# A change to a kernel

A Trainium2 kernel in raw Bass. Each change is traced through the code before it is run; then its result is given, and at the end why.

## The inputs

From the reference program:

~~~python
kernel_name = 'mk_xattn_seq_d1_seqx_r2_432b35'
~~~

The reference program's inputs, by name, type and shape:

~~~text
x: float32 [16, 256, 512]
ctx_1024: float32 [16, 256, 512]
fside_BxSx2_0: float32 [16, 256, 2]
fside_BxS2x2_0: float32 [16, 256, 2]
mask_BxS2_bf1: bool [16, 256]
L0_xattn_q_norm_g: float32 [512]
L0_xattn_q_norm_b: float32 [512]
L0_xattn_kv_norm_g: float32 [512]
L0_xattn_kv_norm_b: float32 [512]
L0_xattn_in_proj_w: float32 [1536, 512]
L0_xattn_in_proj_b: float32 [1536]
L0_xattn_out_proj_w: float32 [512, 512]
L0_xattn_out_proj_b: float32 [512]
L0_xattn_spatial_scale: float32 [16]
L0_xattn_spatial_offset: float32 [16]
L0_xattn_mlp_norm_g: float32 [512]
L0_xattn_mlp_norm_b: float32 [512]
L0_xattn_mlp_w1: float32 [2048, 512]
L0_xattn_mlp_b1: float32 [2048]
L0_xattn_mlp_w2: float32 [512, 2048]
L0_xattn_mlp_b2: float32 [512]
~~~

## The kernel

This version passes the check below. Parts that the changes do not touch are left out, as marked.

~~~python
import itertools
import math
from contextlib import ExitStack
import concourse.bass as bass
from concourse import mybir
F32 = mybir.dt.float32
F16 = mybir.dt.float16
BF16 = mybir.dt.bfloat16
U8 = mybir.dt.uint8
ALU = mybir.AluOpType
ACT = mybir.ActivationFunctionType
AX = mybir.AxisListType
P = 128
LN_EPS = 1e-05
TINY = 1e-20
HI, LO = 0, 1
# ... lines 17 to 21 left out
P_SCALE = 2.0 ** 14
class Gate:
    def __init__(self, engine):
        self.engine, self.reached = engine, {}
    def wait_ge(self, sem, value):
        if value > self.reached.get(id(sem), 0):
            self.reached[id(sem)] = value
            self.engine.wait_ge(sem, value)
def due(slot, first, every, count):
    k, rest = divmod(slot - first, every)
    return (k,) if rest == 0 and 0 <= k < count else ()
def build_block(nc, x, ctx, tok_xy, q_xy, mask, w_qkv, w_o, w_1, w_2, cols, b_o, b_2, sp_scale, sp_offset, out, w2_dram):
    B, L, D = x.shape
    T = ctx.shape[1]
    H = sp_scale.shape[1]
    HD = D // H
    FF = w_1.shape[1]
    KT = D // P
    LC, TC = L // P, T // P
    HG, HPG = H // 4, 4
    MT = FF // P
    N_ITEMS = B * H
    N_HG = B * HG
    N_TILES = B * LC
    SCORE_SCALE = float(HD) ** -0.5
    assert (B, L, T, D, HD, KT, HG, MT) == (16, 256, 256, 512, 32, 4, 4, 16)
    es = ExitStack()
    with es:
        ARENA, ARENA_END = 16512, 229344
        at, top = {}, [ARENA]
        def sb(name, shape, dt, off=None):
            size = mybir.dt.size(dt)
            for n in shape[1:]:
                size *= n
            if off is None:
                off = top[0]
                top[0] += (size + 31) // 32 * 32
                assert top[0] <= ARENA_END, (name, top[0])
            at[name] = off
# ... lines 61 to 66 stand in the diff
        half = sb("half", [P, 2, 4], F32)
        stats = sb("stats", [P, 6, 6], F32)
        mean_var = sb("mean_var", [P, 6, 2], F32)
        var_eps = sb("var_eps", [P, 6], F32)
        rstd = sb("rstd", [P, 6], F32)
        neg_max = sb("neg_max", [P, SOFT_RING, LC], F32)
        shift = sb("shift", [P, 6], F32)
# ... lines 74 to 79 stand in the diff
        hid_scale = sb("hid_scale", [P, 4], F32)
        bias_qkv = sb("bias_qkv", [P, 3 * KT], F32)
        bias_1 = sb("bias_1", [P, MT], F32)
        b_o_sb = sb("b_o", [P, D], F32)
        b_2_sb = sb("b_2", [P, D], F32)
# ... lines 85 to 91 left out
        w_2_last = sb("w_2_last", [P, CH, 2, D], F16, at["xT"])
        qk_parts = sb("qk_parts", [P, 3, 3, L], F16)
        stack = sb("stack", [P, STACK_RING, HPG, 2, L], F16)
        soft = sb("soft", [P, SOFT_RING, LC, T], F32)
        p_nat = sb("p_nat", [P, NAT_RING, 2, LC, T], F16)
# ... lines 97 to 103 stand in the diff
        dist = sb("dist", [P, DIST_RING, LC, T], F32)
        attnT = sb("attnT", [P, 2, HG, L], F16)
        x1 = sb("x1", [P, X1_RING, D], F32)
        opening = [at["x1"] + (X1_RING - 1) * D * 4]
        def early(name, shape, dt):
            off = opening[0]
            opening[0] += (math.prod(shape[1:]) * mybir.dt.size(dt) + 31) // 32 * 32
            assert opening[0] <= at["x1"] + X1_RING * D * 4
# ... lines 112 to 126 left out
        ident = early("ident", [P, P], F32)
        diag_out = early("diag_out", [P, P], F32)
        h_nat = sb("h_nat", [P, 2, 2, D], F16)
        tok_rows = sb("tok_rows", [P, 2, T], F32, at["h_nat"])
        hT = sb("hT", [P, 2, 2, 2 * KT, P], F16)
        u = sb("u", [P, U_RING, CH, L], F32)
        hid = sb("hid", [P, HID_RING, CH, 2, L], F16)
        w_stage = [sb(f"w_stage{i}", [P, KT, D], F32, at["w_1"] + i * KT * D * 4) for i in range(4)]
# ... lines 135 to 152 left out
        ps_pv = bank("ps_pv")
# ... lines 154 to 156 left out
        ps_down = [bank("ps_down0"), bank("ps_down1")]
        def sem(name):
            return es.enter_context(nc.semaphore(name))
        def sems(name, count):
            return [sem(f"{name}{i}") for i in range(count)]
        DMA = 16
        G_Q, B_Q, G_KV, B_KV, B_IN, G_M, B_M, B_1 = 0, 4, 8, 12, 16, 28, 32, 36
        SEC_Q, SEC_K, SEC_V, SEC_O = range(4)
        ITEM, GROUP, BATCH = 1, HPG, H
        W1, W2 = range(2)
        N_CHUNKS = MT // CH
        FIRST = 2 * H
        FIRST_HG = FIRST // HPG
        RUN = 2 * HPG
        N_RUNS, FIRST_RUNS = N_ITEMS // RUN, FIRST // RUN
        ATTEND = RUN + 4
        ATTEND_WHOLE = (9, 12, 16, 20, 26, 28, 32, 36)
        FIRST_TILES = 2 * LC
        SPLIT = N_ITEMS - FIRST
        def n_split(i):
            return i - FIRST + 1
        TWO_BANKS = N_ITEMS - 6
        def score_bank(i):
            return ps_qk if i >= TWO_BANKS and i % 2 else ps_s
        def n_summed(k):
            return k - FIRST // 2 + 1
# ... lines 183 to 185 left out
        LAST_CHUNK = B * N_CHUNKS - 1
        LAST_STEP = N_STEPS - CH
        HALF = D // 2
        FIRST_SLOT, LAST_SLOT = -32, DOWN + N_STEPS + 5
        s_cols, s_small, s_bo, s_b2, s_mask, s_id = [sem(n) for n in ("s_cols", "s_small", "s_bo", "s_b2", "s_mask", "s_id")]
        s_raw, s_st, s_ag, s_ve, s_rs, s_ap = sems("s_raw", 4), sem("s_st"), sem("s_ag"), sem("s_ve"), sem("s_rs"), sem("s_ap")
        s_xhi, s_xlo, s_xt = sem("s_xhi"), sem("s_xlo"), sems("s_xt", 4)
        s_qk, s_qkhi, s_qklo, s_stack = sem("s_qk"), sem("s_qkhi"), sem("s_qklo"), sems("s_stack", STACK_RING)
        s_v, s_vhi, s_vlo = sem("s_v"), sem("s_vhi"), sem("s_vlo")
        s_xy_second = sem("s_xy_second")
# ... lines 196 to 202 stand in the diff
        s_hhi, s_hlo, s_ht = sem("s_hhi"), sem("s_hlo"), sems("s_ht", 2)
        s_m1, s_u, s_gelu, s_hidhi, s_hidlo, s_m2, s_out = [
            sem(n) for n in ("s_m1", "s_u", "s_gelu", "s_hidhi", "s_hidlo", "s_m2", "s_out")]
        s_w2, s_store = sems("s_w2_", W2_RING), sems("s_store", X1_RING)
        s_w2l, s_last = sem("s_w2l"), sem("s_last")
        s_w, s_wk, s_wq, s_wc = sems("s_w", 2), sems("s_wk", KT), sems("s_wq", KT), [sems(f"s_wc{i}_", 2) for i in range(C_STAGES)]
        s_colsq, s_colsum, s_tot, s_mix, s_n2, s_pow, s_gs, s_cst = [
            sem(n) for n in ("s_colsq", "s_colsum", "s_tot", "s_mix", "s_n2", "s_pow", "s_gs", "s_cst")]
        s_whi, s_wlo, s_w2st, s_invw, s_wh = sem("s_whi"), sem("s_wlo"), sems("s_w2st", W2_RING), sem("s_invw"), sem("s_wh")
        s_mkept, s_tv, s_brow, s_bcol, s_brow_o, s_bo_all = sem("s_mkept"), sem("s_tv"), sem("s_brow"), sem("s_bcol"), sem("s_brow_o"), sem("s_bo_all")
        s_row, s_bturn = sem("s_row"), sem("s_bturn")
        s_wpart = {1: sem("s_wpart_k"), 0: sem("s_wpart_q")}
        s_fhi, s_rhi, s_xhi0, s_head0 = sem("s_fhi"), sem("s_rhi"), sem("s_xhi0"), sem("s_head0")
        s_gram, s_spread, s_top = sem("s_gram"), sem("s_spread"), sem("s_top")
# ... lines 217 to 224 left out
        GRAM = (-31, -29, -4, -1, 1, 4, 8, 12, 16, 19, 22, 25)
        DIAGONAL = (-28, -25, -3, 0, 2, 5, 9, 13, 17, 20, 23, 26)
        TOTAL = (-30, -28, -3, 0, 2, 5, 9, 13, 17, 20, 23, 26)
        NORM = (-27, -24, -2, 1, 3, 6, 10, 14, 18, 21, 24, 27)
        GAIN = (-26, -22, 0, 2, 4, 7, 11, 15, 19, 22, 25, 28)
# ... lines 230 to 237 stand in the diff
            first = 2 * run % HG
            return slice(first, first + 2)
        def run_bank():
            return ps_pv[:].rearrange("p (g l) -> p g l", g=2)
        def n_hi(w, k):
# ... lines 243 to 245 left out
        def n_half(b, tt):
            return 2 * b + tt + 1
# ... lines 248 to 251 left out
        def n_stack(G):
            return DMA * (HPG * (G // STACK_RING + 1) + G // HG + 1 - (0 if G % STACK_RING else 2))
# ... lines 254 to 257 left out
        def n_pt(i):
            return DMA * (i // PT_RING - (FIRST - 1 - i % PT_RING) // PT_RING)
        QK_PROJ = -7
        V_PROJ, O_PROJ, H_APPLY = (0, 4), (22, 23), (24, 25)
        def of_batch(slot, steady):
            for tt in range(LC):
# ... lines 264 to 274 left out
        for slot in range(FIRST_SLOT, LAST_SLOT):
# ... lines 276 to 293 left out
        ROWS = 32 * (KT - 1) + 1
# ... lines 295 to 300 left out
        def of_tensor(w):
# ... lines 302 to 377 left out
        def half_chunk(part):
            return slice(part * CH // 2, (part + 1) * CH // 2)
        last_banks = (ps_down[1], ps_vo)
        def sync_program(engine):
# ... lines 382 to 385 left out
            def load_coordinates(b):
                gate.wait_ge(s_sq, 4 * b)
                gate.wait_ge(s_ht[0], DMA * (b - 2))
                e.dma_start(tok_rows[:], tok_xy[b:b + 1].to_broadcast([P, 2, T])).then_inc(s_xy, DMA)
            def stack_copies(G):
                b, ring = G // HG, G % STACK_RING
# ... lines 392 to 394 left out
                for j in range(HPG):
                    src = qk_parts[32 * j:32 * j + 32, :, G % 2:G % 2 + 2, :].rearrange("p r w l -> p r (w l)")
                    dst = stack[0:96, ring, j, :, :].rearrange("p w l -> p (w l)")
                    e.dma_start(dst, src).then_inc(s_head0 if G == 0 and j == 0 else s_stack[ring], DMA)
                if b > 0 and G % HG < STACK_RING:
                    mask_copy(G)
            def mask_copy(G):
                b, ring = G // HG, G % STACK_RING
                gate.wait_ge(*((s_mkept, DMA) if b else (s_mrow, 2)))
                src = (mask_kept if b else mask_row)[b:b + 1, :].rearrange("p (o t) -> p o t", o=1).to_broadcast([1, HPG, T])
# ... lines 405 to 411 stand in the diff
            def keep_mask():
                gate.wait_ge(s_mrow, 2)
                e.dma_start(mask_kept, mask_row[:]).then_inc(s_mkept, DMA)
            def x_turn(b, n):
# ... lines 416 to 418 left out
                else:
                    gate.wait_ge(s_qk, n_qk(4 * (b - 1) + 3, 0))
                    gate.wait_ge(s_v, n_half(b - 1, 1))
                e.dma_start_transpose(xT_of(b, n // 2)[:, n % 2, :, :], x_parts(b, n).rearrange("p w d -> p (w d)")).then_inc(s_xt[n], DMA)
            def h_turn(b, tt):
                gate.wait_ge(s_hlo, n_half(b, tt))
                gate.wait_ge(s_m1, MT * (b - 1))
                gate.wait_ge(s_wlo, n_piece(4, 1))
                if b == 1:
                    for ring in range(2):
                        gate.wait_ge(s_w2st[ring], n_made((MT - 1 - ring) // W2_RING * W2_RING + ring))
                e.dma_start_transpose(hT[:, b % 2, tt, :, :], h_nat[:, tt, :, :].rearrange("p w d -> p (w d)")).then_inc(s_ht[tt], DMA)
            def load_residual(t):
                ring = t % X1_RING
# ... lines 433 to 438 left out
                if t == KT + 1:
                    gate.wait_ge(s_turn, FIRST)
                    gate.wait_ge(s_gs, GS_ALL)
                    gate.wait_ge(s_wlo, n_piece(2 * N_CHUNKS - 1, KT - 1))
                gate.wait_ge(s_store[ring], DMA * (t // X1_RING))
                e.dma_start(x1[:, ring, :], x_rows[t]).then_inc(s_res[ring], DMA)
            def load_w2(s):
                ring = s % W2_RING
# ... lines 447 to 449 left out
                e.dma_start(w2_stage(s), w2_dram[s % MT]).then_inc(s_w2[ring], DMA)
# ... lines 451 to 455 left out
            def store_last():
                for part in range(2):
                    gate.wait_ge(s_out, N_TILES + part)
                    mine = slice(part * HALF, (part + 1) * HALF)
                    e.dma_start(out_rows[N_TILES - 1][:, mine], x1[:, (N_TILES - 1) % X1_RING, mine]).then_inc(s_store[(N_TILES - 1) % X1_RING], DMA)
# ... lines 461 to 477 left out
            def load_small():
                e.dma_start(scale_neg[:], sp_scale.to_broadcast([P, H])).then_inc(s_small, DMA)
                e.dma_start(offset_sb[:], sp_offset.to_broadcast([P, H])).then_inc(s_small, DMA)
# ... lines 481 to 483 left out
            def load_out_bias():
                e.dma_start(b_o_sb[:], b_o.to_broadcast([P, D])).then_inc(s_bo, DMA)
            def load_mlp_bias():
                e.dma_start(b_2_sb[:], b_2.to_broadcast([P, D])).then_inc(s_b2, DMA)
# ... lines 488 to 542 left out
        def tensor_program(engine):
            e, gate = engine, Gate(engine)
            def weight_bias(sec, pieces=range(KT)):
# ... lines 546 to 549 left out
                for k in pieces:
# ... lines 551 to 554 left out
                    for q in range(KT):
                        mm = e.matmul(ps_bias[sec][32 * q:32 * q + 1, 0:P], cols_sb[:, b_ln + k:b_ln + k + 1], w_stage[sec][:, k, q * P:(q + 1) * P],
# ... lines 557 to 563 left out
            def turn_bias_1():
                gate.wait_ge(s_row, ROW_1)
                for c in range(N_CHUNKS):
                    mm = e.transpose(bias_turned(ps_bias_1, c), rows_1[0:ROWS, c * P:(c + 1) * P], ident[0:ROWS, 0:ROWS])
                mm.then_inc(s_bturn)
            def w1_bias(c, k):
                gate.wait_ge(s_wc[STAGE_OF[c]][k // 2], n_staged(c))
                for q in range(KT):
                    mm = e.matmul(ps_bias_1[32 * q:32 * q + 1, c * P:(c + 1) * P], cols_sb[:, B_M + k:B_M + k + 1], staged(c, k)[:, q * P:(q + 1) * P],
# ... lines 573 to 575 left out
            def value_bias_out(pieces):
                gate.wait_ge(s_bcol, BIAS_V)
                gate.wait_ge(s_w[1], DMA)
                for k in pieces:
                    mm = e.matmul(ps_pv[:], bias_v[:, k, :], w_stage[SEC_O][:, k, :], start=(k == 0), stop=(k == KT - 1))
# ... lines 581 to 593 left out
            def mix_spread():
                gate.wait_ge(s_mix, 4)
                gate.wait_ge(s_id, ID_EYE)
                for n in range(3):
                    mm = e.matmul(spread_of[:, n * P:(n + 1) * P], mix[:, n:n + 1].to_broadcast([P, P]), ident[:], start=True, stop=True)
                mm.then_inc(s_spread)
# ... lines 600 to 606 left out
            def gram(w):
                gate.wait_ge(s_n2, w)
                gate.wait_ge(s_wh, w)
                for k in range(KT):
                    landed(w, k)
                    rows = upper_halves(w, k)
                    for q in range(KT):
                        block = rows[:, q * P:(q + 1) * P]
                        mm = e.matmul(gram_of(w), block, block, start=(k == 0 and q == 0), stop=(k == KT - 1 and q == KT - 1))
                mm.then_inc(s_gram)
            def qk_project():
                for G in range(N_HG):
                    b, hg = divmod(G, HG)
                    for which, sec in ((0, SEC_K), (1, SEC_Q)):
# ... lines 621 to 626 left out
                        for k in range(KT):
                            if G == 0:
                                gate.wait_ge(s_wpart[sec], k + 1)
                            for wp, xp in PASSES:
                                last = (k, wp, xp) == (KT - 1,) + PASSES[-1]
                                mm = e.matmul(qk_of(G, which)[0], w_sec[sec][:, wp, k, hg * P:(hg + 1) * P],
                                              xT_of(b, which)[:, :, xp * KT + k, :], start=(k, wp, xp) == (0, 0, 0), stop=last)
                                if last:
                                    mm.then_inc(s_qk)
                                yield
            def vo_project():
                for use in vo_uses:
# ... lines 639 to 642 left out
                    else:
                        gate.wait_ge(s_alo, 2 * b + 2)
# ... lines 645 to 647 left out
                    for k in range(KT):
                        for xp, wp in PASSES:
                            first, last = (k, xp, wp) == (0, 0, 0), (k, xp, wp) == (KT - 1,) + PASSES[-1]
                            if kind == "v":
                                mm = e.matmul(bank[:], xT_of(b, 0)[:, tt, xp * KT + k, :],
                                              w_sec[SEC_V][:, wp, k, :], start=first, stop=last)
                            else:
                                mm = e.matmul(bank[:], attnT[:, xp, k, tt * P:(tt + 1) * P],
                                              w_sec[SEC_O][:, wp, k, :], start=first, stop=last)
                            if last:
                                mm.then_inc(s_v if kind == "v" else s_o)
                            yield
            def scores(i):
                ring, j = (i // 4) % STACK_RING, i % 4
                query = query_side(i // 4)
                gate.wait_ge(*((s_head0, 2 * DMA) if i == 0 else (s_stack[ring], n_stack(i // 4))))
# ... lines 664 to 669 left out
                bank = score_bank(i)
                for lc in range(LC):
                    mm = e.matmul(bank[:, lc * T:(lc + 1) * T], stack[0:97, ring, j, query, lc * P:(lc + 1) * P],
                                  stack[0:97, ring, j, 1 - query, :], start=True, stop=True)
                mm.then_inc(s_score)
# ... lines 675 to 699 stand in the diff
                for i in range(RUN * run, RUN * run + RUN):
                    gate.wait_ge(s_pt[i % PT_RING], n_pt(i))
                gate.wait_ge(*v_ready(b, 1))
                gate.wait_ge(s_alo, run)
                gate.wait_ge(s_x1, 2 * b)
                rounds = [(tc, pp, vp) for tc in range(TC) for pp, vp in PASSES]
                for g in range(2):
                    for n, (tc, pp, vp) in enumerate(rounds):
                        for j in range(HPG):
                            i = RUN * run + HPG * g + j
                            mm = e.matmul(ps_pv[32 * j:32 * j + 32, g * L:(g + 1) * L], v_parts[:, b % 2, tc, vp, i % H * HD:(i % H + 1) * HD],
                                          pT[:, i % PT_RING, pp * LC * TC + tc:(pp + 1) * LC * TC:TC, :],
                                          start=(n == 0), stop=(n == len(rounds) - 1))
                mm.then_inc(s_pv)
            def mlp_up(s):
                b, m = divmod(s, MT)
                for tt in range(LC):
# ... lines 717 to 721 left out
                for k in range(KT):
                    for wp, xp in PASSES:
                        mm = e.matmul(ps_up[s % 2][:, 0:L], w_1_sb[:, wp, k, m * P:(m + 1) * P], hT[:, b % 2, :, xp * KT + k, :],
                                      start=(k, wp, xp) == (0, 0, 0), stop=(k, wp, xp) == (KT - 1,) + PASSES[-1])
                mm.then_inc(s_m1)
            def mlp_down(s):
# ... lines 728 to 731 left out
                gate.wait_ge(s_whole, FIRST)
                gate.wait_ge(s_wh, N_W)
                for tt in range(LC):
                    if m == 0:
                        gate.wait_ge(s_out, 2 * (b - 1) + tt + 1)
                    for hp, wp in PASSES:
                        left, first, last = hid[:, chunk % HID_RING, i, hp, tt * P:(tt + 1) * P], (m, hp, wp) == (0,) + PASSES[0], (m, hp, wp) == (MT - 1,) + PASSES[-1]
                        if 2 * b + tt == N_TILES - 1:
                            for part in range(2):
                                mm = e.matmul(last_banks[part][:, 0:HALF], left, w_2_sb[:, s % W2_RING, wp, part * HALF:(part + 1) * HALF], start=first, stop=last)
                        else:
                            mm = e.matmul(ps_down[tt][:], left, w_2_sb[:, s % W2_RING, wp, :], start=first, stop=last)
                mm.then_inc(s_m2)
            def mlp_down_last():
                gate.wait_ge(s_w2l, CH * DMA)
                for bank, tt, at_col in ((ps_down[0][:], 0, slice(0, D)), (last_banks[0][:, 0:HALF], 1, slice(0, HALF)), (last_banks[1][:, 0:HALF], 1, slice(HALF, D))):
                    for i in range(CH):
                        gate.wait_ge(s_hidlo, LAST_CHUNK + 1 + 2 * i // CH)
                        for hp, wp in PASSES:
                            mm = e.matmul(bank, hid[:, LAST_CHUNK % HID_RING, i, hp, tt * P:(tt + 1) * P], w_2_last[:, i, wp, at_col],
                                          start=False, stop=(i, hp, wp) == (CH - 1,) + PASSES[-1])
                    mm.then_inc(s_last)
# ... lines 754 to 768 left out
            for slot in range(FIRST_SLOT, LAST_SLOT + 1):
# ... lines 770 to 811 left out
                for step in due(slot, 1, ITEM, MT):
# ... lines 813 to 817 left out
                    o_left = 2 * STEPS if list(of_batch(slot, O_PROJ))[0][1] == 0 else o_left
                vo_done = min(O_FILL if o_left else VO_FILL, vo_ready)
                o_left = max(0, o_left - O_FILL)
                for _ in range(vo_done):
# ... lines 822 to 827 stand in the diff
                    if slot == ATTEND + RUN * run + (1 if run == N_RUNS - 1 else 0):
                        attend(run)
                for i in due(slot, UP, ITEM, N_ITEMS - 1 - UP):
                    scores(UP + 1 + i)
                if 3 <= slot < DOWN and slot not in (UP - 1, UP + 1):
                    taken = 1 + (2 if due(slot, 3, ITEM, FIRST) else 0) + (5 if slot in ATTEND_WHOLE else 0) + (6 if slot % 2 else 0) + (6 if slot >= UP else 0)
                    taken += vo_done + (1 if due(slot, 1, ITEM, MT) else 0) + (5 if slot in GRAM else 0)
                    taken += 4 * len(VALUE_BIAS.get(slot, ()))
                    gate.wait_ge(s_bcol, BIAS_Q)
                    gate.wait_ge(s_whole, min(slot - 3, FIRST))
                    keep_busy(ps_down[slot % 2], max(0, SLOT_STEPS - taken))
# ... lines 839 to 842 left out
        def scalar_program(engine):
# ... lines 844 to 847 left out
            def bias_row(sec):
# ... lines 849 to 851 left out
                e.activation(row_of(sec)[0:ROWS, :], bias_rows(ps_bias[sec]), ACT.Copy).then_inc(s_row)
            def bias_rows_1():
# ... lines 854 to 856 left out
                e.activation(rows_1[0:ROWS, :], ps_bias_1[0:ROWS, :], ACT.Copy).then_inc(s_row)
            def weight_hi(sec, pieces):
                gate.wait_ge(s_gs, GAINED_Q if sec == SEC_Q else GS[AT[sec]])
                for k in pieces:
                    scale = factor[:, 2:3] if sec == SEC_O else gain[:, sec, k:k + 1]
                    e.activation(w_sec[sec][:, HI, k, :], w_stage[sec][:, k, :], ACT.Copy, scale=scale).then_inc(s_whi)
            def w1_hi(c, k):
# ... lines 864 to 866 left out
                e.activation(w_1_sb[:, HI, k, c * D:(c + 1) * D], staged(c, k), ACT.Copy, scale=gain_1[:, c, k:k + 1]).then_inc(s_whi)
            def w2_hi(s):
# ... lines 869 to 872 left out
                e.activation(w_2_made[s % W2_RING][:, HI, :], staged(N_CHUNKS + c, m), ACT.Copy, scale=w_2_scale[:, c:c + 1]).then_inc(s_whi)
            def v_hi(b, tt):
                gate.wait_ge(s_v, n_half(b, tt))
                if b < 2:
                    e.activation(v_whole[:, b, tt, :], ps_vo[:], ACT.Copy).then_inc(s_vhi)
                    return
                gate.wait_ge(s_pv, attended(H * (b - 1) - 1))
                e.activation(v_parts[:, b % 2, tt, HI, :], ps_vo[:], ACT.Copy).then_inc(s_vhi)
            def qk_hi(G, which):
# ... lines 882 to 888 left out
                src, hi, _ = qk_of(G, which)
                twice = src.rearrange("p (o l) -> p o l", o=1).to_broadcast([P, 2, L])
                e.activation(hi, twice, ACT.Identity, bias=qk_bias(G, which)).then_inc(s_qkhi)
            def exps(i):
                ring = i % SOFT_RING
                gate.wait_ge(s_inv, min((i - SOFT_RING) // 2 + 1, FIRST // 2))
                gate.wait_ge(s_one, n_summed((i - SOFT_RING) // 2))
                for lc in range(LC):
                    gate.wait_ge(s_max, 2 * i + lc + 1)
                    e.activation(soft[:, ring, lc, :], soft[:, ring, lc, :], ACT.Exp, scale=-1.0, bias=neg_max[:, ring, lc:lc + 1],
                                 accum_out=row_sum[:, ring, lc:lc + 1]).then_inc(s_exp)
            def scaled_sums(k):
                pair_of = slice(2 * k % SOFT_RING, 2 * k % SOFT_RING + 2)
                gate.wait_ge(s_exp, 4 * k + 4)
                gate.wait_ge(s_inv, k - SOFT_RING // 2 + 1)
# ... lines 904 to 915 stand in the diff
            def weight_hi_first(sec):
                gate.wait_ge(s_gs, GAINED_Q if sec == SEC_Q else GS[AT[sec]])
                for k in range(KT):
                    e.activation(w_sec[sec][:, HI, k, 0:P], w_stage[sec][:, k, 0:P], ACT.Copy, scale=gain[:, sec, k:k + 1]).then_inc(s_fhi)
            def dist_square(b, c):
# ... lines 921 to 926 left out
                for lc in range(LC):
                    dst = (dist[:, b % DIST_RING, lc, :], sq_of(b)[:, lc, :])[c]
                    col = (b * LC + lc) * 2 + c
                    e.activation(dst, tok_of(b)[:, c, :], ACT.Square, bias=q_neg[:, col:col + 1]).then_inc(s_sq)
            def load_second():
                e.dma_start(tok_second[:], tok_xy[1:2].to_broadcast([P, 2, T])).then_inc(s_xy_second, DMA)
# ... lines 933 to 936 left out
            def up_out(s):
# ... lines 938 to 943 left out
                e.activation(u[:, chunk % U_RING, i, :], ps_up[s % 2][:, 0:L], ACT.Identity, scale=up_scale[:, chunk % N_CHUNKS:chunk % N_CHUNKS + 1],
# ... lines 945 to 949 left out
            def mlp_gelu_last(part):
                gate.wait_ge(s_u, CH * LAST_CHUNK + (part + 1) * CH // 2)
                tile = u[:, LAST_CHUNK % U_RING, half_chunk(part), :]
                e.activation(tile, tile, ACT.Gelu).then_inc(s_gelu)
            for slot in range(FIRST_SLOT, LAST_SLOT + 1):
# ... lines 955 to 959 left out
                for k in due(slot, 2 + FIRST, 2, SPLIT // 2):
                    scaled_sums(FIRST // 2 + k)
                for which in range(2):
                    for G in qk_at(slot, QK_PROJ + 2 * which + 1):
                        if not 0 <= slot < UP:
                            qk_hi(G, which)
# ... lines 966 to 971 stand in the diff
                    exps(i)
                for which in range(2):
                    for G in qk_at(slot, QK_PROJ + 2 * which + 1):
                        if 0 <= slot < UP:
                            qk_hi(G, which)
                for run in due(slot, ATTEND + 1, RUN, N_RUNS):
                    if slot < UP:
                        attn_hi(run)
                for s in steps_at(slot, UP, 1, N_STEPS):
                    up_out(s)
                for tt in range(TC):
# ... lines 983 to 992 left out
                for half_of in due(slot, 0, ITEM, 2):
                    weight_hi(SEC_V, range(2 * half_of, 2 * half_of + 2))
                for half_of in due(slot, 2, ITEM, 2):
# ... lines 996 to 998 left out
                if slot == -6:
                    dist_square(1, 0)
                if slot == -4:
                    dist_square(1, 1)
                    dist_sqrt(0)
                if slot == -1:
                    dist_sqrt(1)
                for c in range(2):
                    if slot == -25:
                        dist_square(0, c)
                    for b in after_first(slot, -1 + c):
                        dist_square(b, c)
                for step in due(slot, 4, ITEM, MT):
                    w1_hi(*divmod(step, KT))
                for s in due(slot, 20, ITEM, MT):
# ... lines 1014 to 1016 left out
                for part in due(slot, UP + CH * LAST_CHUNK + 2, CH // 2, 2):
                    mlp_gelu_last(part)
                for b in after_first(slot, 9):
                    dist_sqrt(b)
        def vector_program(engine):
# ... lines 1022 to 1040 left out
            def square_norm(w):
                gate.wait_ge(s_tot, w + 2)
                mine, square = norm2[:, w:w + 1], ps_tot[:, of_tensor(w)]
                if w in BIASED:
                    bias = {AT[s]: s for s in (SEC_K, SEC_Q, SEC_V)}.get(w, 5 + w - AT_W1)
                    gate.wait_ge(s_mix, 4)
                    e.tensor_scalar(mine, square, bias_d[:, bias:bias + 1], TINY, ALU.add, ALU.max).then_inc(s_n2)
                else:
                    e.tensor_scalar(mine, square, TINY, None, ALU.max).then_inc(s_n2)
            def gains(w):
                gate.wait_ge(s_pow, w + 1)
                mine, my_inv = norm[:, w:w + 1], inv[:, w:w + 1]
                e.reciprocal(my_inv, mine).then_inc(s_invw)
# ... lines 1054 to 1086 left out
            def hidden_scales():
                gate.wait_ge(s_pow, N_W + 1)
                e.reciprocal(inv[:, N_W:N_W + 1], norm[:, N_W:N_W + 1]).then_inc(s_invw)
# ... lines 1090 to 1099 left out
            def bias_column(sec):
                part = slice(sec * KT, (sec + 1) * KT)
# ... lines 1102 to 1105 left out
                e.tensor_scalar(bias_qkv[:, part], bias_qkv[:, part], b_scale[:, sec:sec + 1], None, ALU.mult).then_inc(s_bcol)
            def bias_v_spread():
                gate.wait_ge(s_bturn, ROW_V)
                part = slice(SEC_V * KT, (SEC_V + 1) * KT)
# ... lines 1110 to 1112 left out
                e.tensor_copy(bias_v[:], bias_qkv[:, part].rearrange("p (k o) -> p k o", o=1).to_broadcast([P, KT, P])).then_inc(s_bcol)
            def bias_out():
                gate.wait_ge(s_brow_o, 1)
                gate.wait_ge(s_bo, DMA)
                e.tensor_tensor(b_o_sb[:], ps_pv[:], b_o_sb[:], ALU.add).then_inc(s_bo_all)
# ... lines 1118 to 1121 left out
            def weight_lo_first(sec, pieces):
                for k in pieces:
                    gate.wait_ge(s_fhi, KT * AT[sec] + k + 1)
                    e.scalar_tensor_tensor(out=w_sec[sec][:, LO, k, 0:P], in0=w_stage[sec][:, k, 0:P], scalar=gain[:, sec, k:k + 1],
                                           in1=w_sec[sec][:, HI, k, 0:P], op0=ALU.mult, op1=ALU.subtract).then_inc(s_wpart[sec])
# ... lines 1127 to 1133 left out
            def weight_lo(sec, pieces):
                for k in pieces:
                    gate.wait_ge(s_whi, n_hi(AT[sec], k))
                    scale = factor[:, 2:3] if sec == SEC_O else gain[:, sec, k:k + 1]
# ... lines 1138 to 1141 left out
            def w1_lo(c, k):
# ... lines 1143 to 1146 left out
                e.scalar_tensor_tensor(out=w_1_sb[:, LO, k, c * D:(c + 1) * D], in0=staged(c, k), scalar=gain_1[:, c, k:k + 1],
                                       in1=w_1_sb[:, HI, k, c * D:(c + 1) * D], op0=ALU.mult, op1=ALU.subtract).then_inc(s_wlo)
            def w2_lo(s):
                c, m = divmod(s, CH)
                gate.wait_ge(s_whi, n_hi(AT_W2, s))
                e.scalar_tensor_tensor(out=w_2_made[s % W2_RING][:, LO, :], in0=staged(N_CHUNKS + c, m), scalar=w_2_scale[:, c:c + 1],
                                       in1=w_2_made[s % W2_RING][:, HI, :], op0=ALU.mult, op1=ALU.subtract).then_inc(s_wlo)
# ... lines 1154 to 1171 left out
            def x_lo(b, n):
                gate.wait_ge(*((s_xhi, n_tile(b - 1, n)) if b else (s_xhi0, n + 1)))
                e.tensor_tensor(x_parts(b, n)[:, LO, :], raw[:, n, :], x_parts(b, n)[:, HI, :], ALU.subtract).then_inc(s_xlo)
            def h_lo(b, tt):
                gate.wait_ge(s_hhi, n_half(b, tt))
                e.tensor_tensor(h_nat[:, tt, LO, :], x1_n[:], h_nat[:, tt, HI, :], ALU.subtract).then_inc(s_hlo)
            def v_lo(b, tt):
                hi, lo = [v_parts[:, b % 2, tt, part, :] for part in (HI, LO)]
                gate.wait_ge(s_vhi, n_half(b, tt))
                e.tensor_tensor(lo, ps_vo[:], hi, ALU.subtract).then_inc(s_vlo)
            def qk_lo(G, which):
                gate.wait_ge(s_qkhi, n_qk(G, which))
                src, hi, lo = qk_of(G, which)
                e.scalar_tensor_tensor(out=lo, in0=src, scalar=qk_bias(G, which), in1=hi[:, 0, :], op0=ALU.add, op1=ALU.subtract).then_inc(s_qklo)
            def score_max(i):
                ring = i % SOFT_RING
                gate.wait_ge(s_score, i + 1)
                gate.wait_ge(s_bias, i + 1)
                gate.wait_ge(s_exp, 2 * (i - SOFT_RING) + 2)
                gate.wait_ge(s_gs, GS[AT[SEC_Q]])
                for lc in range(LC):
                    e.tensor_tensor_reduce(soft[:, ring, lc, :], score_bank(i)[:, lc * T:(lc + 1) * T], soft[:, ring, lc, :], factor[:, 0:1],
# ... lines 1194 to 1203 stand in the diff
                e.reciprocal(row_inv[:, pair_of, :], row_one[:, pair_of, :]).then_inc(s_inv)
            def p_lo(i):
                nat, ring = i % NAT_RING, i % SOFT_RING
                gate.wait_ge(s_phi, n_split(i))
                for lc in range(LC):
# ... lines 1209 to 1218 stand in the diff
                gate.wait_ge(s_o, t + 1)
                gate.wait_ge(s_xbo, t + 1)
                gate.wait_ge(s_gs, GS[AT[SEC_O]])
                e.scalar_tensor_tensor(out=tile, in0=vo_bank(("o", b, tt))[:], scalar=factor[:, 3:4], in1=tile, op0=ALU.mult, op1=ALU.add).then_inc(s_x1)
            def h_stats(b, tt):
                t = 2 * b + tt
                gate.wait_ge(s_x1, t + 1)
# ... lines 1226 to 1234 left out
            def hid_lo(chunk):
                gate.wait_ge(s_hidhi, chunk + 1)
                e.scalar_tensor_tensor(out=hid[:, chunk % HID_RING, :, LO, :], in0=u[:, chunk % U_RING, :, :], scalar=hid_scale[:, chunk % N_CHUNKS:chunk % N_CHUNKS + 1],
                                       in1=hid[:, chunk % HID_RING, :, HI, :], op0=ALU.mult, op1=ALU.subtract).then_inc(s_hidlo)
            def hid_lo_last(part):
                gate.wait_ge(s_hidhi, LAST_CHUNK + 1 + part)
                mine = half_chunk(part)
                at_scale = LAST_CHUNK % N_CHUNKS
                e.scalar_tensor_tensor(out=hid[:, LAST_CHUNK % HID_RING, mine, LO, :], in0=u[:, LAST_CHUNK % U_RING, mine, :], scalar=hid_scale[:, at_scale:at_scale + 1],
                                       in1=hid[:, LAST_CHUNK % HID_RING, mine, HI, :], op0=ALU.mult, op1=ALU.subtract).then_inc(s_hidlo)
            def mlp_out_last():
                gate.wait_ge(s_xb2, N_TILES)
                for n, (bank, t, at_col) in enumerate(((ps_down[0][:], N_TILES - 2, slice(0, D)), (last_banks[0][:, 0:HALF], N_TILES - 1, slice(0, HALF)),
                                                       (last_banks[1][:, 0:HALF], N_TILES - 1, slice(HALF, D)))):
# ... lines 1249 to 1251 left out
            def mlp_out(t):
                tile = x1[:, t % X1_RING, :]
                gate.wait_ge(s_m2, MT * (t // 2 + 1))
                gate.wait_ge(s_xb2, t + 1)
                e.scalar_tensor_tensor(out=tile, in0=ps_down[t % 2][:], scalar=factor[:, 4:5], in1=tile, op0=ALU.mult, op1=ALU.add).then_inc(s_out)
            for slot in range(FIRST_SLOT, LAST_SLOT + 1):
                if slot == -31:
# ... lines 1259 to 1264 stand in the diff
                for k in due(slot, 2, 2, N_ITEMS // 2):
                    inverse(k)
                for s in due(slot, 21, ITEM, MT):
                    if slot in W2_FIRST:
                        w2_lo(s)
# ... lines 1270 to 1353 left out
        def gpsimd_program(engine):
# ... lines 1355 to 1378 left out
            def x_hi(b, n):
# ... lines 1380 to 1386 left out
                e.tensor_scalar(x_parts(b, n)[:, HI, :], raw[:, n, :], 1.0, 1.0, ALU.mult, ALU.mult).then_inc(s_xhi)
            def weight_hi_rest(sec, pieces):
                gate.wait_ge(s_gs, GAINED_Q)
                gate.wait_ge(s_wpart[SEC_Q], KT)
                for k in pieces:
                    e.tensor_scalar(w_sec[sec][:, HI, k, P:D], w_stage[sec][:, k, P:D], gain[:, sec, k:k + 1], 1.0, ALU.mult, ALU.mult).then_inc(s_rhi)
            def h_hi(b, tt):
                gate.wait_ge(s_hap, n_half(b, tt))
                gate.wait_ge(s_ht[tt], DMA * b)
                if tt == 1:
                    gate.wait_ge(s_bturn, ROW_Q)
                e.tensor_scalar(h_nat[:, tt, HI, :], x1_n[:], 1.0, 1.0, ALU.mult, ALU.mult).then_inc(s_hhi)
            def dist_sum(b):
# ... lines 1400 to 1411 stand in the diff
                gate.wait_ge(s_wlo, n_piece(2 * N_CHUNKS - 1, min(i - FIRST, KT - 1)))
                if i - NAT_RING >= FIRST:
                    gate.wait_ge(s_pt[(i - NAT_RING) % PT_RING], n_pt(i - NAT_RING))
                for lc in range(LC):
                    mine = e.tensor_scalar(p_nat[:, nat, HI, lc, :], soft[:, ring, lc, :], row_inv[:, ring, lc:lc + 1], 1.0, ALU.mult, ALU.mult)
                mine.then_inc(s_phi)
            def bias_tile(i):
                b, h = divmod(i, H)
                gate.wait_ge(s_dist, b + 1)
                gate.wait_ge(s_turn, min(i - SOFT_RING + 1, FIRST))
                gate.wait_ge(s_plo, n_split(i - SOFT_RING))
                gate.wait_ge(s_cst, 3)
                e.tensor_scalar(soft[:, i % SOFT_RING, :, :], dist[:, b % DIST_RING, :, :], scale_neg[:, h:h + 1], offset_sb[:, h:h + 1],
                                ALU.mult, ALU.add).then_inc(s_bias)
            def hid_hi(chunk):
# ... lines 1427 to 1430 left out
                e.tensor_scalar(hid[:, chunk % HID_RING, :, HI, :], u[:, chunk % U_RING, :, :], hid_scale[:, chunk % N_CHUNKS:chunk % N_CHUNKS + 1], 1.0,
                                ALU.mult, ALU.mult).then_inc(s_hidhi)
            def hid_hi_last(part):
                gate.wait_ge(s_gelu, LAST_CHUNK + 1 + part)
                gate.wait_ge(s_m2, CH * (LAST_CHUNK - HID_RING + 1))
                mine = half_chunk(part)
                at_scale = LAST_CHUNK % N_CHUNKS
                e.tensor_scalar(hid[:, LAST_CHUNK % HID_RING, mine, HI, :], u[:, LAST_CHUNK % U_RING, mine, :], hid_scale[:, at_scale:at_scale + 1], 1.0,
                                ALU.mult, ALU.mult).then_inc(s_hidhi)
            def add_b_o(t):
                tile = x1[:, t % X1_RING, :]
                gate.wait_ge(s_res[t % X1_RING], DMA * (t // X1_RING + 1))
                gate.wait_ge(s_bo_all, 1)
# ... lines 1444 to 1455 left out
            for ring in range(STACK_RING):
                e.memset(stack[96:97, ring, :, query_side(ring), :], 1.0).then_inc(s_id)
            gate.wait_ge(s_id, ID_STACK)
            e.memset(ident[:], 1.0).then_inc(s_id)
            gate.wait_ge(s_id, ID_EYE - 1)
            e.affine_select(ident[:], ident[:], pattern=[[-1, P]], compare_op=ALU.is_equal, fill=0.0, base=0, channel_multiplier=1).then_inc(s_id)
            for slot in range(FIRST_SLOT, LAST_SLOT + 1):
# ... lines 1463 to 1470 left out
                    norm_apply(b, n)
                for b, n in at_tile(slot, (-20, -19, -11, -10), (FIRST_SLOT - 1,) * 4, (3, 4, 6, 7), (12, 13, 21, 22)):
                    if (b, n // 2) != (1, 1):
                        x_hi(b, n)
                for b, tt in of_batch(slot, behind(H_APPLY, 1)):
# ... lines 1476 to 1486 stand in the diff
                for w in range(AT[SEC_V], N_W):
                    if slot == NORM[w]:
                        norm_root(w)
                for sec, pieces, at_slot in ((SEC_K, range(KT), -23), (SEC_Q, range(2), -21), (SEC_Q, range(2, KT), -2)):
# ... lines 1491 to 1500 left out
                for part in due(slot, UP + CH * LAST_CHUNK + 3, CH // 2, 2):
                    hid_hi_last(part)
                for tt in range(LC):
# ... lines 1504 to 1516 left out
def kernel(**inputs):
# ... lines 1518 to 1522 left out
    B, L, D = x.shape
# ... lines 1524 to 1551 left out
~~~

## The check

Each version is built for the chip and then run in the instruction-level simulator with its race detector on. The run must end, and the outputs must be finite and agree with the reference within bounds. A version can fail by a data race, a semaphore race, a deadlock, NaN or inf, wrong values, a read of memory that it has not written, or a refusal by the build. The simulator fills memory that was never written with NaN and refuses most reads of bytes that still belong to an earlier tile.

## Change 1, to the kernel above

~~~diff
--- before.py
+++ after.py
@@ -61,6 +61,7 @@
             return nc.alloc_sbuf_tensor_at(name, shape, dt, offset=off)
         SOFT_RING, NAT_RING, PT_RING, STACK_RING, DIST_RING, X1_RING, U_RING, HID_RING, W2_RING = 6, 4, 9, 2, 2, 6, 2, 2, 3
         CH, XT_RING, C_STAGES = 4, 3, 5
+        INV_RING, WHOLE_RING = 12, PT_RING - 1
         scale_neg = sb("scale_neg", [P, H], F32)
         offset_sb = sb("offset", [P, H], F32)
         q_neg = sb("q_neg", [P, B * LC * 2], F32)
@@ -74,6 +75,7 @@
         row_sum = sb("row_sum", [P, SOFT_RING, LC], F32)
         row_one = sb("row_one", [P, SOFT_RING, LC], F32)
         row_inv = sb("row_inv", [P, SOFT_RING, LC], F32)
+        first_inv = sb("first_inv", [P, INV_RING, LC], F32)
         b_scale = sb("b_scale", [P, 2], F32)
         factor = sb("factor", [P, 5], F32)
         up_scale = sb("up_scale", [P, 4], F32)
@@ -97,7 +99,8 @@
         pT = sb("pT", [P, PT_RING, 2 * LC * TC, P], F16)
         v_parts = sb("v_parts", [P, 2, TC, 2, D], F16)
         x_first = sb("x_first", [P, 2, 2, D], F16, at["pT"])
-        pT_whole = sb("pT_whole", [P, PT_RING, TC, L], F32, at["pT"])
+        pT_whole = sb("pT_whole", [P, WHOLE_RING, TC, L], F32, at["pT"])
+        attn_first = sb("attn_first", [P, 2, L], F32, at["pT"] + WHOLE_RING * TC * L * 4)
         tok_second = sb("tok_second", [P, 2, T], F32, at["pT"] + 2 * TC * L * 4)
         sq_second = sb("sq_second", [P, LC, T], F32, at["pT"] + 3 * TC * L * 4)
         v_whole = sb("v_whole", [P, 2, TC, D], F32, at["v_parts"])
@@ -196,7 +199,7 @@
         s_xy, s_sq, s_d2, s_dist, s_mrow = sem("s_xy"), sem("s_sq"), sem("s_d2"), sem("s_dist"), sem("s_mrow")
         s_bias, s_score, s_max, s_exp, s_one, s_inv, s_phi, s_plo = [
             sem(n) for n in ("s_bias", "s_score", "s_max", "s_exp", "s_one", "s_inv", "s_phi", "s_plo")]
-        s_pnorm, s_turn, s_whole = sem("s_pnorm"), sem("s_turn"), sem("s_whole")
+        s_invspread, s_invall, s_scaled, s_turn, s_whole = [sem(n) for n in ("s_invspread", "s_invall", "s_scaled", "s_turn", "s_whole")]
         s_pt, s_pv, s_ahi, s_alo = sems("s_pt", PT_RING), sem("s_pv"), sem("s_ahi"), sem("s_alo")
         s_res, s_xbo, s_o, s_x1, s_xb2 = sems("s_res", X1_RING), sem("s_xbo"), sem("s_o"), sem("s_x1"), sem("s_xb2")
         s_hst, s_hag, s_hve, s_hrs, s_hap = [sem(n) for n in ("s_hst", "s_hag", "s_hve", "s_hrs", "s_hap")]
@@ -230,8 +233,6 @@
         ROW_K, ROW_Q, ROW_V, ROW_1 = 1, 2, 3, 4
         def n_piece(n, k):
             return 4 + KT * n + k + 1
-        def p_unit(run):
-            return 1.0 if run < FIRST_RUNS else 1.0 / P_SCALE
         def attended(i):
             return i // HPG + 1 if i < FIRST else FIRST_HG + (i - FIRST) // RUN + 1
         def run_groups(run):
@@ -405,7 +406,10 @@
                 e.dma_start(stack[96:97, ring, :, 1 - query_side(G), :], src).then_inc(s_head0 if G == 0 else s_stack[ring], DMA)
             def p_turn(i):
                 gate.wait_ge(s_plo, n_split(i))
-                if i >= PT_RING:
+                if i < FIRST + PT_RING:
+                    gate.wait_ge(s_pv, FIRST_HG)
+                    gate.wait_ge(s_alo, FIRST_RUNS)
+                else:
                     gate.wait_ge(s_pv, attended(i - PT_RING))
                 src = p_nat[:, i % NAT_RING, :, :, :].rearrange("p w c t -> p (w c t)")
                 e.dma_start_transpose(pT[:, i % PT_RING, :, :], src).then_inc(s_pt[i % PT_RING], DMA)
@@ -675,25 +679,35 @@
             def turn(i):
                 ring = i % SOFT_RING
                 gate.wait_ge(s_bcol, BIAS_Q)
-                gate.wait_ge(s_pnorm, i + 1)
+                gate.wait_ge(s_exp, 2 * i + 2)
                 gate.wait_ge(s_whole, i - 1)
                 for tc in range(TC):
                     for lc in range(LC):
                         at_col = tc * L + lc * P
                         mm = e.transpose(ps_down[i % 2][:, at_col:at_col + P], soft[:, ring, lc, tc * P:(tc + 1) * P], ident[:])
                 mm.then_inc(s_turn)
+            def spread_inverse(G):
+                gate.wait_ge(s_inv, 2 * G + 2)
+                gate.wait_ge(s_bo_all, 1)
+                gate.wait_ge(s_invall, G)
+                gate.wait_ge(s_x1, 2 * (G // HG))
+                for lc in range(LC):
+                    for j in range(HPG):
+                        mm = e.matmul(ps_pv[32 * j:32 * j + 32, L + lc * P:L + (lc + 1) * P],
+                                      first_inv[:, (HPG * G + j) % INV_RING, lc:lc + 1].to_broadcast([P, HD]), ident[:], start=True, stop=True)
+                mm.then_inc(s_invspread)
             def attend_whole(G):
                 b, hg = divmod(G, HG)
                 gate.wait_ge(s_whole, HPG * G + HPG)
                 gate.wait_ge(s_vhi, n_half(b, 1))
                 gate.wait_ge(s_bo_all, 1)
-                gate.wait_ge(s_alo, G // 2)
+                gate.wait_ge(s_scaled, G)
                 gate.wait_ge(s_x1, 2 * (G // HG))
                 for tc in range(TC):
                     for j in range(HPG):
                         h = hg * HPG + j
-                        mm = e.matmul(ps_pv[32 * j:32 * j + 32, G % 2 * L:(G % 2 + 1) * L], v_whole[:, b, tc, h * HD:(h + 1) * HD],
-                                      pT_whole[:, (HPG * G + j) % PT_RING, tc, :], start=(tc == 0), stop=(tc == TC - 1))
+                        mm = e.matmul(ps_pv[32 * j:32 * j + 32, 0:L], v_whole[:, b, tc, h * HD:(h + 1) * HD],
+                                      pT_whole[:, (HPG * G + j) % WHOLE_RING, tc, :], start=(tc == 0), stop=(tc == TC - 1))
                 mm.then_inc(s_pv)
             def attend(run):
                 b = 2 * run // HG
@@ -822,6 +836,8 @@
                     next(vo)
                 vo_ready -= vo_done
                 for G in range(FIRST_HG):
+                    if slot == ATTEND_WHOLE[G] - 1:
+                        spread_inverse(G)
                     if slot == ATTEND_WHOLE[G]:
                         attend_whole(G)
                 for run in range(FIRST_RUNS, N_RUNS):
@@ -904,12 +920,20 @@
                 e.activation(row_one[:, pair_of, :], row_sum[:, pair_of, :], ACT.Copy, scale=1.0 / P_SCALE).then_inc(s_one)
             def whole(i):
                 gate.wait_ge(s_turn, i + 1)
-                gate.wait_ge(s_pv, attended(i - PT_RING))
-                e.activation(pT_whole[:, i % PT_RING, :, :].rearrange("p c l -> p (c l)"), ps_down[i % 2][:], ACT.Copy).then_inc(s_whole)
+                gate.wait_ge(s_pv, attended(i - WHOLE_RING))
+                e.activation(pT_whole[:, i % WHOLE_RING, :, :].rearrange("p c l -> p (c l)"), ps_down[i % 2][:], ACT.Copy).then_inc(s_whole)
+            def inverse_out(G):
+                gate.wait_ge(s_invspread, G + 1)
+                gate.wait_ge(s_alo, G // 2)
+                e.activation(attn_first[:, G % 2, :], ps_pv[:, L:2 * L], ACT.Copy).then_inc(s_invall)
             def attn_hi(run):
+                gate.wait_ge(s_o, n_half(2 * run // HG - 1, 1))
+                if run < FIRST_RUNS:
+                    gate.wait_ge(s_scaled, 2 * run + 2)
+                    e.activation(attnT[:, HI, run_groups(run), :], attn_first[:], ACT.Copy).then_inc(s_ahi)
+                    return
                 gate.wait_ge(s_pv, attended(RUN * run + RUN - 1))
-                gate.wait_ge(s_o, n_half(2 * run // HG - 1, 1))
-                e.activation(attnT[:, HI, run_groups(run), :], run_bank(), ACT.Copy, scale=p_unit(run)).then_inc(s_ahi)
+                e.activation(attnT[:, HI, run_groups(run), :], run_bank(), ACT.Copy, scale=1.0 / P_SCALE).then_inc(s_ahi)
             def first_x_hi(n):
                 gate.wait_ge(s_ap, n + 1)
                 e.activation(x_parts(0, n)[:, HI, :], raw[:, n, :], ACT.Copy).then_inc(s_xhi0)
@@ -966,6 +990,9 @@
                 for run in due(slot, ATTEND + 1, RUN, N_RUNS):
                     if slot >= UP:
                         attn_hi(run)
+                for G in range(FIRST_HG):
+                    if slot == ATTEND_WHOLE[G]:
+                        inverse_out(G)
                 for i in due(slot, 4, ITEM, FIRST):
                     whole(i)
                 for i in due(slot, 0, ITEM, N_ITEMS):
@@ -1194,10 +1221,11 @@
                                            3.0e38, ALU.add, ALU.min, neg_max[:, ring, lc:lc + 1]).then_inc(s_max)
             def inverse(k):
                 pair_of = slice(2 * k % SOFT_RING, 2 * k % SOFT_RING + 2)
-                gate.wait_ge(s_pnorm, min(2 * k - SOFT_RING + 2, FIRST))
                 if k < FIRST // 2:
+                    kept = slice(2 * k % INV_RING, 2 * k % INV_RING + 2)
                     gate.wait_ge(s_exp, 4 * k + 4)
-                    e.reciprocal(row_inv[:, pair_of, :], row_sum[:, pair_of, :]).then_inc(s_inv)
+                    gate.wait_ge(s_pv, attended(2 * k - INV_RING + 1))
+                    e.reciprocal(first_inv[:, kept, :], row_sum[:, pair_of, :]).then_inc(s_inv)
                     return
                 gate.wait_ge(s_one, n_summed(k))
                 gate.wait_ge(s_plo, n_split(2 * k - SOFT_RING + 1))
@@ -1209,10 +1237,18 @@
                     mine = e.scalar_tensor_tensor(out=p_nat[:, nat, LO, lc, :], in0=soft[:, ring, lc, :], scalar=row_inv[:, ring, lc:lc + 1],
                                                   in1=p_nat[:, nat, HI, lc, :], op0=ALU.mult, op1=ALU.subtract)
                 mine.then_inc(s_plo)
+            def attn_scale(G):
+                mine = attn_first[:, G % 2, :]
+                gate.wait_ge(s_pv, G + 1)
+                gate.wait_ge(s_invall, G + 1)
+                e.tensor_tensor(mine, ps_pv[:, 0:L], mine, ALU.mult).then_inc(s_scaled)
             def attn_lo(run):
                 gate.wait_ge(s_ahi, run + 1)
-                e.scalar_tensor_tensor(out=attnT[:, LO, run_groups(run), :], in0=run_bank(), scalar=p_unit(run), in1=attnT[:, HI, run_groups(run), :],
-                                       op0=ALU.mult, op1=ALU.subtract).then_inc(s_alo)
+                hi, lo = [attnT[:, part, run_groups(run), :] for part in (HI, LO)]
+                if run < FIRST_RUNS:
+                    e.tensor_tensor(lo, attn_first[:], hi, ALU.subtract).then_inc(s_alo)
+                    return
+                e.scalar_tensor_tensor(out=lo, in0=run_bank(), scalar=1.0 / P_SCALE, in1=hi, op0=ALU.mult, op1=ALU.subtract).then_inc(s_alo)
             def add_residual(b, tt):
                 t = 2 * b + tt
                 tile = x1[:, t % X1_RING, :]
@@ -1259,6 +1295,9 @@
                     column_sums()
                 for i in due(slot, 0, ITEM, N_ITEMS):
                     score_max(i)
+                for G in range(FIRST_HG):
+                    if slot == ATTEND_WHOLE[G] + 1:
+                        attn_scale(G)
                 for tt in range(LC):
                     for b in due(slot, DOWN + MT, BATCH, B - 1):
                         mlp_out(2 * b + tt)
@@ -1400,12 +1439,6 @@
                 gate.wait_ge(s_sq, 4 * b + 4)
                 d = dist[:, b % DIST_RING, :, :]
                 e.tensor_tensor(d, d, sq_of(b)[:], ALU.add).then_inc(s_d2)
-            def p_normalise(i):
-                ring = i % SOFT_RING
-                gate.wait_ge(s_inv, i // 2 + 1)
-                for lc in range(LC):
-                    mine = e.tensor_scalar(soft[:, ring, lc, :], soft[:, ring, lc, :], row_inv[:, ring, lc:lc + 1], 1.0, ALU.mult, ALU.mult)
-                mine.then_inc(s_pnorm)
             def p_hi(i):
                 nat, ring = i % NAT_RING, i % SOFT_RING
                 gate.wait_ge(s_inv, i // 2 + 1)
@@ -1476,11 +1509,8 @@
                     h_hi(b, tt)
                 for i in due(slot, -2, ITEM, N_ITEMS):
                     bias_tile(i)
-                for i in due(slot, 2, ITEM, N_ITEMS):
-                    if i < FIRST:
-                        p_normalise(i)
-                    else:
-                        p_hi(i)
+                for i in due(slot, 2 + FIRST, ITEM, SPLIT):
+                    p_hi(FIRST + i)
                 for n, at_slot in ((2, 6), (3, 7)):
                     if slot == at_slot:
                         x_hi(1, n)
~~~

### Trace

1. The diff in its order:
- Adds `INV_RING = 12` and `WHOLE_RING = 8`.
- Adds SBUF `first_inv`.
- `pT_whole` shrinks to 8 slots; `attn_first` [P, 2, L] F32 is placed behind it inside `pT`.
- `s_pnorm` goes; `s_invspread`, `s_invall` and `s_scaled` come.
- `p_unit` goes.
- `p_turn` takes new waits on `s_pv` and `s_alo`.
- `turn` waits on `s_exp`.
- New PE `spread_inverse` writes `ps_pv` columns L to 2L.
- `attend_whole` now writes only columns 0 to L and waits `s_scaled`.
- Scalar: `whole` on the new ring, new `inverse_out`, changed `attn_hi`.
- Vector: `inverse` writes `first_inv`; new `attn_scale`; changed `attn_lo`.
- GpSimd: `p_normalise` goes.

2. Space. `first_inv` takes 12·2·4 = 96 bytes per partition, small growth. A `pT` slot is 8·128·2 = 2048 bytes and a `pT_whole` slot is 2·256·4 = 2048, so eight slots fill 16384 bytes. `attn_first` is 2048 bytes at 16384, ending at 18432 = 9·2048. It fits exactly.

3. Do the aliases in `pT` survive the removed chain through `s_pnorm`? `x_first` covers slots 0 and 1, `tok_second` slot 2, `sq_second` slot 3; none touches slot 8. `dist_sqrt(1)` is on the scalar queue at slot -1, ahead of the first `whole` at slot 4. The first projections consume the transposed tiles before scores, and scores come before `turn`. Nothing new opens here.

4. `soft`. `turn(i)` waits `s_exp` 2i+2, both halves of `exps(i)`. `bias_tile` still waits `s_turn` i-5 before reusing the slot. The unnormalised exponentials are then multiplied by the inverse after attention. This algebra holds, because the inverse belongs to a query row, which is a column of the attended result.

5. Shape of the spread. `first_inv[:, slot, lc:lc+1]` broadcast to [P, 32] is the stationary operand and `ident` is moving, so output [32, 128] has each column l equal to the inverse for query l. The output partitions 32j match head j, and the columns L + lc·P match `attn_first`. The values are finite and correctly placed.

6. `first_inv` reuse. `inverse(6)` writes slots 0 and 1 and waits `attended(1)` = 1, after group 0's spread on PE. `inverse(10)` waits `attended(9)` = 3, and `inverse(15)` waits `attended(19)` = 5. Groups 0, 2 and 4 are the last readers respectively. The Trainium skill's TensorE page states that matmuls complete in program order, so `s_pv` covers the earlier spread.

7. `whole(i)` with ring 8: i=8 at slot 12 needs `s_pv` 1 (attend at 9), i=16 at slot 20 needs 3 (slot 16), i=28 at slot 32 needs 6 (slot 28). In the other direction, `attend_whole(7)` at 36 needs `whole(31)` at 35. No cycle.

8. The new chain: spread on PE at A-1, `inverse_out` on scalar at A, attend on PE at A, `attn_scale` on vector at A+1. `spread_inverse(7)` at 35 needs `s_inv` 16, from slot 32. `inverse_out(4)` at 26 needs `s_alo` 2, the second run. `attn_hi(3)` at scalar slot 37 needs `s_scaled` 8 from vector slot 37. The exact slots of `attn_lo`, `bias_out` and `p_turn` are left out; the printed lines show no cycle.

9. `attn_first` bytes. `inverse_out(G)` waits `s_alo` G//2, so the run that used the half has been read. `attn_scale` waits both `s_pv` G+1 and `s_invall` G+1. `attn_hi` waits `s_scaled` 2·run+2. `p_turn(35)` overwrites slot 8 after `s_alo` 4. These bytes are closed.

10. Bank `ps_pv`: who separates engines in it? It is one 2 KiB bank; columns 0 to L and L to 2L share it. `inverse_out(G)` reads `ps_pv[:, L:2 * L]` on scalar, across all four quadrants. `attend_whole(G)` writes columns 0 to L in all four quadrants. Its waits are `s_whole` 4G+4, `s_vhi`, `s_bo_all`, `gate.wait_ge(s_scaled, G)` and `s_x1`. For G = 0, `s_scaled` 0 is no wait, and `s_whole` 4 comes from `whole(3)` at scalar slot 7, ahead of `inverse_out(0)` at slot 9. The middle trip G = 4 takes `s_scaled` 4, which proves only `inverse_out(3)`; `whole(19)` is at slot 23, before slot 26. The last, G = 7, takes `s_whole` 32 from slot 35, before `inverse_out(7)` at 36. `s_invall` G+1 is never awaited by the attend.

11. Can another PE wait between the spread and the attend cover it? For every G but 7, `keep_busy` at slot A-1 waits `s_whole` A-4, from `whole(A-5)` at scalar slot A-1, again before `inverse_out`. `turn` waits `s_whole` i-1 and `s_exp`, both lagging. For G = 0 the `s_whole` wait at slot 8 is 5, from `whole(4)` at scalar slot 8. None of these reaches an instruction behind `inverse_out(0)`. Some PE lines at slot starts are left out, but no printed wait orders the pair.

12. Does a bank-mate at different columns matter? The Trainium skill's PSUM page says two engines on one bank and quadrant at once collide even at disjoint columns, reads included, and that guarding must be by bank and quadrant. The old version kept to this: both halves were attended, then read, and the next write waited `s_alo`.

13. A second place of the same kind: `spread_inverse(G+1)` waits `s_invall` G+1 but not `s_scaled` G+1. For G = 4 the spread of group 5 is at PE slot 27 and `attn_scale(4)`, reading columns 0 to L, is at vector slot 27. The `s_inv` 12 it needs comes from vector slot 24. Nothing printed orders these either.

14. Weighing. Bytes, rings and arithmetic close, and no cycle appears. The missing order is between PE writes and scalar or vector reads in `ps_pv`; the one against the scalar read recurs for every group from G = 0. The forecast is a PSUM bank conflict reported as a data race, first at `attend_whole(0)` against `inverse_out(0)`. What remains for a pass is an unseen wait.

Verdict before the run: it fails with a data race (chance of passing: 22 in 100).

### Result

The version failed with a data race.

~~~text
PsumBankConflict: PSUM bank conflict (core 0): PE WRITE(ps_pv) and the earlier Activation READ(ps_pv) both use PSUM bank 1, partitions 0-31, and nothing orders them: the earlier instruction is Activation instruction #74 and engine PE is only synchronized with Activation instructions through #72.
Prior Instruction I-2257 : ACT Activation wait:S[s_invspread]>=1 out=[dt.float32@attn_first_90_set:[[512, 128], [1, 256]]] in=[dt.float32@ps_pv_set+256:[[512, 128], [1, 256]], 0, 1, 0] func=ActivationFunctionType.Copy  update:S[s_invall]++1
Current Instruction I-12079 :  PE Matmult wait:S[s_vhi]>=2 out=[dt.float32@ps_pv_set:[[512, 32], [1, 256]]] in=[dt.float32@pT_whole_89_set:[[4096, 128], [1, 256]], dt.float32@v_whole_93_set:[[2048, 128], [1, 32]]] start_tensor_calc=True stop_tensor_calc=False tile_size=(128, 32) tile_position=(0, 0) 
~~~

## Trying a fix

Step 10 found this fault. The message's PE write is the first `attend_whole` matmul into `ps_pv`, bank 1, partitions 0-31; Activation #74 is `inverse_out(0)`, while PE is synchronized only through #72. Step 13 names the sister gap, `spread_inverse` against `attn_scale`, mended here too.

~~~diff
--- before.py
+++ after.py
@@ -690,5 +690,5 @@
                 gate.wait_ge(s_inv, 2 * G + 2)
                 gate.wait_ge(s_bo_all, 1)
-                gate.wait_ge(s_invall, G)
+                gate.wait_ge(s_scaled, G)
                 gate.wait_ge(s_x1, 2 * (G // HG))
                 for lc in range(LC):
@@ -702,5 +702,5 @@
                 gate.wait_ge(s_vhi, n_half(b, 1))
                 gate.wait_ge(s_bo_all, 1)
-                gate.wait_ge(s_scaled, G)
+                gate.wait_ge(s_invall, G + 1)
                 gate.wait_ge(s_x1, 2 * (G // HG))
                 for tc in range(TC):
~~~

Each use of the bank becomes one line: spread, `inverse_out`, attend, `attn_scale`, next spread. The `s_alo` wait inside `inverse_out` stood in the old attend, so it closes no new cycle. The tightest place is `spread_inverse(5)` at slot 27, which now needs `attn_scale(4)` of vector slot 27, behind `score_max(27)`; its scores are likely issued earlier on PE. A left-out order, or a later fault hidden so far, is the remaining risk; a pass is likelier. Chance of passing: 77 in 100.

The patched version passed the check.

The pass confirms that the two waits together leave no conflict and no deadlock; the patched version was not run on a chip. It cures the fault: `attend_whole(G)` now follows `inverse_out(G)`'s read, and `spread_inverse(G)` follows `attn_scale(G-1)`'s. It gives up those two overlaps. The `s_scaled` hunk was not tested alone. The forecast's word on where the scores are issued was a guess at left-out lines.

## Why change 1 failed

The deciding rule is order per bank and quadrant, not per byte; it comes from the Trainium skill's PSUM page. The kernel before the change filled both halves, read them after `s_pv`, and held the next write with `gate.wait_ge(s_alo, G // 2)`.

A chip can be harmed: that page measures collisions even at disjoint columns, mostly with wrong read data and status 1004. Neither version was run on a chip, so whether these two accesses overlap in time there is not shown.

The trace in hindsight. The forecast was right. Step 10 decided it, and step 12 supplied the bank rule. The result settles the doubt in step 11 about left-out PE lines for G = 0: no wait there covers the read. Step 8's absence of a cycle rested partly on left-out slots; the patched version's pass bears it out with two later waits added. Step 13's second place is not named by the message, since the check stopped before it. The patched version orders that pair too, so no run showed it as a fault alone.

To carry over. When a change splits one PSUM bank into two column ranges with different writers and readers, check that any two accesses by different engines to the same quadrant of that bank are ordered, one way or the other, whichever columns they touch. Start with the first group, where a wait for count G is empty.
